# A change to a kernel

A Trainium2 kernel in raw Bass. Each change is traced through the code before it is run; then its result is given, and at the end why.

## The inputs

From the reference program:

~~~python
kernel_name = 'mk_conv_seq_d2_conv_nchw64_d1e6c0'
~~~

The reference program's inputs, by name, type and shape:

~~~text
x: float32 [16, 64, 128, 128]
L0_conv_lpf: float32 [7]
L1_conv_fg_w1: float32 [16, 64]
L1_conv_fg_w2: float32 [64, 16]
L1_conv_q_w: float32 [64, 64]
L1_conv_q_b: float32 [64]
L1_conv_sr1_w: float32 [64, 64, 8, 8]
L1_conv_sr1_b: float32 [64]
L1_conv_ln1_g: float32 [64]
L1_conv_ln1_b: float32 [64]
L1_conv_kv1_w: float32 [64, 128]
L1_conv_kv1_b: float32 [128]
L1_conv_sr2_w: float32 [64, 64, 16, 16]
L1_conv_sr2_b: float32 [64]
L1_conv_ln2_g: float32 [64]
L1_conv_ln2_b: float32 [64]
L1_conv_kv2_w: float32 [64, 128]
L1_conv_kv2_b: float32 [128]
L1_conv_dw_w: float32 [64, 1, 3, 3]
L1_conv_proj_w: float32 [64, 64]
L1_conv_proj_b: float32 [64]
~~~

## The kernel

This version passes the check below. Parts that the changes do not touch are left out, as marked.

~~~python
from contextlib import ExitStack
import numpy as np
import concourse.bass as bass
from concourse import mybir
F32 = mybir.dt.float32
BF16 = mybir.dt.bfloat16
ALU = mybir.AluOpType
ACT = mybir.ActivationFunctionType
AX = mybir.AxisListType
B, C, S = 16, 64, 128
NPIX = S * S
HALF = NPIX // 2
RANK = NPIX // 2
KH = 65
CK = 87
STEPS = 26
WAITS = 4
ORDER = [*range(33, 65), *range(33), *range(65, 128)]
AHEAD = 2
NP = 4
CUTS = [HALF * i // NP for i in range(NP + 1)]
MIDS = [a + int(0.44 * (b - a)) for a, b in zip(CUTS, CUTS[1:])]
SIGNED = sum(b - m for m, b in zip(MIDS, CUTS[1:]))
REMW = np.array([61, 62, 63, 64, 65, 66, 125, 126, 127])
REMY = np.array([128, 129, 130, 131, 132, 256, 257, 258, 259, 260])
BIG = 1.0e30
SMALL = {}
_off = 0
for _n, _w in (("ident", 128), ("pair", 128), ("ones64", 64), ("cdft", 128), ("sdft", 128), ("nsdft", 128),
               ("fdft", 128), ("edft", 128), ("swap", 128), ("phalf", 128),
               ("ut", 261), ("dt", 384), ("d0", 64), ("d1", 64), ("ur", 80), ("w1", 32), ("w2", 128), ("qw", 128), ("qb", 1),
               ("sr1b", 1), ("sr2b", 1), ("ln1g", 1), ("ln1b", 1), ("ln2g", 1), ("ln2b", 1),
               ("kv1w", 128), ("kv2w", 128), ("k1b", 1), ("v1b", 1), ("k2b", 1), ("v2b", 1),
               ("dw", 9), ("pw", 128)):
    SMALL[_n] = (_off, _w)
    _off += _w
NSMALL = _off
class Queue:
    def __init__(self, sem):
        self.sem, self.count, self.ops, self.seen = sem, 0, [], {}
    def wait(self, *tokens):
        for t in tokens:
            if t is not None and self.seen.get(t[0], 0) < t[1]:
                self.seen[t[0]] = t[1]
                self.ops.append(lambda e, t=t: e.wait_ge(t[0], t[1]))
    def do(self, fn, *tokens, inc=True):
        self.wait(*tokens)
        if not inc:
            self.ops.append(fn)
            return None
        self.count += 1
        self.ops.append(lambda e: fn(e).then_inc(self.sem, 1))
        return (self.sem, self.count)
    def dma(self, sem, n, out, in_, *tokens):
        self.wait(*tokens)
        self.ops.append(lambda e: e.dma_start(out, in_).then_inc(sem, 16))
        return (sem, 16 * n)
    def run(self, e):
        for op in self.ops:
            op(e)
def program(nc, xa, xb, lev, msel, xh, small, sr1w, sr2w, restw, out, nb=B):
    ctx = ExitStack()
    with ctx:
        def sb(name, shape, dt=F32):
            return ctx.enter_context(nc.sbuf_tensor(name, shape, dt))
        def sem(name):
            return ctx.enter_context(nc.semaphore(name))
        cst = sb("cst", [128, NSMALL])
        R5 = sb("R5", [128, 2048])
        R6 = sb("R6", [128, 8192])
        R1 = sb("R1", [128, 10240])
        R2 = sb("R2", [128, 8448])
        Z = sb("Z", [128, C, S])
        R4 = sb("R4", [128, 8448])
        W = sb("Wk", [128, 3072])
# ... lines 76 to 80 left out
        KST = sb("KST", [104, 4, 320], BF16)
        identb = sb("identb", [128, 128], BF16)
        ps = ctx.enter_context(nc.psum_tensor("ps", [128, 8, 512], F32))
        def c(name, rows=128):
            o, w = SMALL[name]
            return cst[0:rows, o:o + w]
# ... lines 87 to 91 left out
        XH = [(R4, R2)[k // 4][:, o:o + 1024].rearrange("p (c w) -> p c w", c=8)
              for k, o in enumerate([0, 1024, 2048, 3072, 4352, 5376, 6400, 7424])]
        RE = R1[:, 0:C * KH].rearrange("p (c k) -> p c k", c=C)
        IM = R1[:, C * KH:2 * C * KH].rearrange("p (c k) -> p c k", c=C)
        MAG = R4[:, 0:66 * C].rearrange("p (k c) -> p k c", c=C)
        GATE = R4[:, 66 * C:132 * C].rearrange("p (k c) -> p k c", c=C)
        MAGT = R2[:, 0:33 * 128]
        HID = R2[0:32, 33 * 128:66 * 128]
        XF = R2[:, 0:S * C].rearrange("p (w c) -> p w c", c=C)
        XFT = R4[:, 0:64 * S].rearrange("p (v h) -> p v h", h=S)
        PB = R1[:, :].rearrange("p (b k n) -> p b k n", b=2, k=10)
        T1 = [W[:, 261 * i:261 * i + 261] for i in range(2)]
        Y = [W[:, 522 + 522 * i:1044 + 522 * i].rearrange("p (j n) -> p j n", j=2) for i in range(2)]
        VT = [W[:, 1566 + 261 * i:1827 + 261 * i] for i in range(2)]
        YR = [W[0:80, 2088 + 261 * i:2349 + 261 * i] for i in range(2)]
        T1R = W[0:72, 2610:2871]
        dr = R4[0:80, 7296:8320].rearrange("p (k n) -> p k n", k=8)
        XR = [W[:, 2872 + 72 * i:2944 + 72 * i].rearrange("p (g w) -> p g w", g=8) for i in range(2)]
        V = [R4[0:CK, 4224 + 1536 * i:5760 + 1536 * i].rearrange("p (i g n) -> p i g n", i=3, g=4) for i in range(2)]
        S1 = [W[:, 512 * i:512 * i + 512].rearrange("p (g k) -> p g k", g=4) for i in range(2)]
        SQR = [W[:, 1024 + 260 * i:1284 + 260 * i].rearrange("p (g k) -> p g k", g=4) for i in range(2)]
        SQI = [W[:, 1544 + 260 * i:1804 + 260 * i].rearrange("p (g k) -> p g k", g=4) for i in range(2)]
        A1 = [W[:, 512 * i:512 * i + 512].rearrange("p (g k) -> p g k", g=4) for i in range(2)]
        A2 = [W[:, 1024 + 512 * i:1536 + 512 * i].rearrange("p (g k) -> p g k", g=4) for i in range(2)]
        RR = [W[:, 2048 + 512 * i:2560 + 512 * i] for i in range(2)]
        XS, XQ, XN, KK = (R2[0:64, 320 * i:320 * i + 320] for i in range(4))
        VS = R2[0:64, 1280:1664]
        KS = R2[0:64, 1664:2144].bitcast(BF16).rearrange("p (l k) -> p l k", l=3)
        VX = R2[:, 2944:3328].rearrange("p (b k) -> p b k", b=12)
        XP = R2[:, 2944:3264]
        VP1 = R2[0:64, 2144:2468].rearrange("p (a b) -> p a b", a=18)
        VP2 = R2[0:64, 2468:2568].rearrange("p (a b) -> p a b", a=10)
        QL = R2[:, 3328:4352].bitcast(BF16)
        TAP1 = R1[:, 0:2048].rearrange("p (t o) -> p t o", o=64)
        TAP2 = R1[:, 2048:10240].rearrange("p (t o) -> p t o", o=64)
        QH = R5[:, 0:1024].bitcast(BF16)
        QM = R5[:, 1024:2048].bitcast(BF16)
        QS = [R6[0:104, 4096 * i:4096 * i + 4096].bitcast(BF16)
              .rearrange("p (h n) -> p h n", h=4) for i in range(2)]
        QS.append(R2[0:104, 4352:8448].bitcast(BF16).rearrange("p (h n) -> p h n", h=4))
        MX = [R2[:, 2576 + 16 * i:2592 + 16 * i].rearrange("p (a b) -> p a b", a=4) for i in range(2)]
        M8 = [R2[:, 2608 + 16 * i:2624 + 16 * i].bitcast(BF16).rearrange("p (a b c) -> p a b c", a=4, c=2)
              for i in range(2)]
        RD = [R2[:, 2640 + 16 * i:2656 + 16 * i].rearrange("p (a b) -> p a b", a=4) for i in range(2)]
        RX = [R2[:, 512 * i:512 * i + 512] for i in range(2)]
        MR = [W[0:8, 2560 + 256 * i:2816 + 256 * i].bitcast(BF16) for i in range(2)]
        OR = [W[:, 512 * i:512 * i + 512] for i in range(2)]
        ON = W[:, 1024:1536]
        RS = [W[:, 1536 + 512 * i:2048 + 512 * i] for i in range(2)]
# ... lines 141 to 147 left out
        sems = [sem("s_pe"), sem("s_act"), sem("s_dve"), sem("s_pool")]
        def queues():
            return [Queue(x) for x in sems] + [Queue(None)]
        def load_next(sp, it, half, *after):
            src = (xa, xb)[half][bass.ds(it, 1), :, :, :].rearrange("a c t n -> (a t) c n")
            for t in range(2):
                tok = sp.dma(s_xc[half], t + 1, xc[64 * t:64 * t + 64, 4096 * half:4096 * half + 4096], src[t, :, :], *after)
            return tok
        def load_image(sp, it, k, *after):
            xr = xh[bass.ds(it, 1), :, :].rearrange("a h n -> (a h) n")
            return sp.dma(s_xh[k], 1, XH[k].rearrange("p c w -> p (c w)"), xr[:, 1024 * k:1024 * k + 1024], *after)
        def add_median(pool, k, *after):
            return pool.do(lambda e: e.tensor_tensor(
                XH[k], XH[k], sB[:, 8 * k:8 * k + 8].unsqueeze(2).to_broadcast([128, 8, 128]), ALU.add), *after)
        def load_rest(sp, *after):
            return sp.dma(s_dr, 1, R4[0:80, 7296:8320], restw, *after)
        def median(pe, act, dve, pool, t_xc, bank, bk, after):
# ... lines 165 to 185 left out
            for k in range(STEPS):
                mid = mids[:, k % 2:k % 2 + 1]
                b = dve.do(lambda e, k=k, mid=mid: e.tensor_tensor(mid, lo, hs[:, k + 1:k + 2], ALU.add), a, a2, up)
                for i in range(NP):
                    o0, o1, o2 = CUTS[i], MIDS[i], CUTS[i + 1]
                    a = dve.do(lambda e, i=i, o0=o0, o1=o1, mid=mid: e.tensor_scalar(
                        junk[:, 0:o1 - o0], xc[:, o0:o1], mid, None, ALU.is_le, ALU.add, accum_out=cnt[:, i:i + 1]),
                        b, *t_xc, after, free, a)
                    s_ = act.do(lambda e, i=i, o1=o1, o2=o2, mid=mid: e.activation(
                        junka[:, 0:o2 - o1], xc[:, o1:o2], ACT.Sign, bias=mid, scale=-1.0,
                        accum_out=cnt[:, NP + i:NP + i + 1]), b, *t_xc, after, free, s_)
                    if i == 0 and up is not None:
                        up = dve.do(lambda e: e.tensor_tensor(hi, hi, lift, ALU.min), up)
                    yield
                pe.do(lambda e: e.matmul(P0(NP), lhsT=c("pair"), rhs=cnt[:, 0:NP], start=True, stop=False),
                      a, s_, bk[0], inc=False)
                free = p = pe.do(lambda e: e.matmul(P0(NP), lhsT=c("phalf"), rhs=cnt[:, NP:2 * NP], start=False, stop=True))
                a = bk[0] = dve.do(lambda e: e.tensor_reduce(g, P0(NP), axis=AX.X, op=ALU.add), p)
# ... lines 204 to 225 left out
            a = dve.do(lambda e: e.tensor_reduce(pm[:, 0:1], mm, axis=AX.X, op=ALU.min), a)
            sw = pe.do(lambda e: e.transpose(ps[0:1, bank, 384:512], pm[:, 0:1], c("ident")), a, bk[0])
            a = bk[0] = dve.do(lambda e: e.tensor_copy(row[:, :], ps[0:1, bank, 384:512]), sw)
            a = dve.do(lambda e: e.tensor_tensor(row[:, 0:64], row[:, 0:64], row[:, 64:128], ALU.min), a)
# ... lines 230 to 237 left out
            a = dve.do(lambda e: e.tensor_scalar(q, q, -1.0, 0.0, ALU.mult, ALU.max), a)
            a = dve.do(lambda e: e.tensor_scalar(dg, c("ident", 64)[:, 0:64], q, None, ALU.mult), a)
            yield
            p = pe.do(lambda e: e.matmul(ps[:, bank, 448:512], lhsT=ones[:, :], rhs=dg, start=True, stop=True), a, bk[0])
            bk[0] = dve.do(lambda e: e.tensor_copy(sB[:, :], ps[:, bank, 448:512]), p)
            done.append(bk[0])
        done = []
        def loop(it):
# ... lines 246 to 248 left out
            BA, BC, BT = [0], [3, 4], [5]
            fA, fC, fT, fB, fD = [None] * len(BA), [None] * len(BC), [None] * len(BT), None, None
            bk7 = [None]
            tX, tA, tB, tC, tV, tZ, tR = {}, {}, {}, {}, {}, {}, {}
            freeT, freeY, freeV, freeVT, freeYR = [None] * 2, [None] * 2, [None] * 2, [None] * 2, [None] * 2
            done.clear()
            med = median(pe, act, dve, pool, t_xc, 7, bk7, None)
            def slot(n=1):
                for _ in range(n if open_[0] else 0):
                    next(med, None)
            def rest_in(r):
                k = r % 2
                for w0, w1, o in ((61, 67, 0), (125, 128, 6)):
                    tX[r] = pool.do(lambda e, w0=w0, w1=w1, o=o: e.tensor_copy(
                        XR[k][:, :, o:o + w1 - w0], XH[r][:, :, w0:w1]), tR.get(r - 2))
            def rest_up(r):
                p = pe.do(lambda e: e.matmul(ps[0:72, 7, 0:261], lhsT=XR[r % 2].rearrange("p g w -> p (g w)"), rhs=ut,
                                             start=True, stop=True), tX[r], bk7[0])
                bk7[0] = tR[r] = dve.do(lambda e: e.tensor_copy(T1R, ps[0:72, 7, 0:261]), p, tR.get(r - 1))
            def rest_up2(r):
                p = pe.do(lambda e: e.matmul(ps[0:80, 7, 0:261], lhsT=c("ur", 72), rhs=T1R, start=True, stop=True),
                          tR[r], bk7[0])
                bk7[0] = tR[r] = act.do(lambda e: e.activation(YR[r % 2], ps[0:80, 7, 0:261], ACT.Relu, scale=4.0),
                                        p, freeYR[r % 2])
            open_ = [False]
            for n in range(C + 6):
                open_[0] = n >= WAITS
                if n % 8 == 0 and n < C:
                    rest_in(n // 8)
                if n < C:
# ... lines 279 to 284 left out
                if 0 <= m < C:
                    k, vb, x = m % 2, (m // 4) % 2, m % len(BT)
                    for i in range(3):
                        p = pe.do(lambda e, i=i, k=k, x=x: e.transpose(ps[0:CK, BT[x], 128 * i:128 * i + 128],
                                                                       VT[k][:, CK * i:CK * i + CK], c("ident")),
                                  tC[m], fT[x], inc=i == 2)
                    freeVT[k] = p
                    tV[m] = fT[x] = dve.do(lambda e, m=m, vb=vb, x=x: e.tensor_copy(
                        V[vb][:, :, m % 4, :], ps[0:CK, BT[x], 0:384].rearrange("p (i n) -> p i n", i=3)), p, freeV[vb])
                m = n - 1
                if 0 <= m < C:
# ... lines 296 to 298 left out
                    for j in range(2):
                        p = pe.do(lambda e, j=j, k=k: e.matmul(ps[:, 1 + j, 0:261], lhsT=ut[:, 128 * j:128 * j + 128],
                                                               rhs=T1[k], start=True, stop=True), tA[m], fB, inc=j == 1)
                    freeT[k] = p
                    tB[m] = fB = act.do(lambda e, k=k: e.activation(Y[k], ps[:, 1:3, 0:261], ACT.Relu, scale=4.0),
# ... lines 304 to 307 left out
                m = n - 5
                if 0 <= m < C and m % 4 == 3:
                    gq, vb = m // 4, (m // 4) % 2
                    for i in range(3):
                        p = pe.do(lambda e, i=i, vb=vb: e.matmul(ps[:, 6, :], lhsT=dt[:, i, :], rhs=V[vb][:, i, :, :],
                                                                 start=i == 0, stop=i == 2), tV[m], fD, inc=i == 2)
                    freeV[vb] = p
                    tZ[gq] = fD = dve.do(lambda e, gq=gq: e.tensor_copy(
                        Z[:, 4 * gq:4 * gq + 4, :], ps[:, 6, :].rearrange("p (g w) -> p g w", g=4)), p, (s_out, 16))
                m = n - 2
                if 0 <= m < C:
                    k, r, x = m % 2, m // 8, m % len(BC)
                    for j in range(2):
                        o = slice(64 * j, 64 * j + 64)
                        pe.do(lambda e, k=k, j=j, o=o, x=x: e.matmul(ps[o, BC[x], 0:261], lhsT=c(f"d{j}"), rhs=Y[k][:, j, :],
                                                                start=True, stop=False), tB[m], tR[r], fC[x], inc=False)
                    for j in range(2):
                        o = slice(64 * j, 64 * j + 64)
                        p = pe.do(lambda e, k=k, m=m, r=r, o=o, x=x: e.matmul(ps[o, BC[x], 0:261], lhsT=dr[:, m % 8, o], rhs=YR[r % 2],
                                                                         start=False, stop=True), inc=j == 1)
                    freeY[k] = p
                    if m % 8 == 7:
                        freeYR[r % 2] = p
                    tC[m] = fC[x] = dve.do(lambda e, k=k, x=x: e.tensor_copy(VT[k], ps[:, BC[x], 0:261]), p, freeVT[k])
                slot(1 if n % 3 else 0)
            last_of = {1: fB, 2: fB, 6: fD, **dict(zip(BA, fA)), **dict(zip(BC, fC)), **dict(zip(BT, fT))}
            f1, fr, fi = ([last_of[b], last_of[b + 1]] for b in (0, 2, 4))
            lD = last_of[6]
# ... lines 336 to 338 left out
            for n in range(17):
                slot(1)
                if n < 16:
                    k = n % 2
                    for i in range(4):
                        p = pe.do(lambda e, n=n, i=i, k=k: e.matmul(
                            ps[:, k, 128 * i:128 * i + 128], lhsT=Z[:, 4 * n + i, :], rhs=c("fdft"),
                            start=True, stop=True), tZ[n], f1[k], inc=i == 3)
                    tS[n] = f1[k] = dve.do(lambda e, k=k: e.tensor_copy(
                        S1[k], ps[:, k, :].rearrange("p (g k) -> p g k", g=4)), p, freeS[k], freeT[0], freeT[1], freeY[0], freeY[1], freeVT[0], freeVT[1])
                m = n - 1
                if m >= 0:
# ... lines 351 to 353 left out
                    pe.do(lambda e, k=k, pr=pr: e.matmul(pr, lhsT=c("cdft"), rhs=S1[k][:, :, 0:65],
                                                         start=True, stop=False), tS[m], fr[k], fi[k], inc=False)
                    p1 = pe.do(lambda e, k=k, pr=pr: e.matmul(pr[:, :, 1:64], lhsT=c("sdft"), rhs=S1[k][:, :, 65:128],
                                                              start=False, stop=True))
                    pe.do(lambda e, k=k, pi=pi: e.matmul(pi, lhsT=c("nsdft"), rhs=S1[k][:, :, 0:65],
                                                         start=True, stop=False), inc=False)
                    p2 = pe.do(lambda e, k=k, pi=pi: e.matmul(pi[:, :, 1:64], lhsT=c("cdft"), rhs=S1[k][:, :, 65:128],
                                                              start=False, stop=True))
# ... lines 362 to 375 left out
            for grp in range(9):
                k = grp % 2
                np_ = 4 if grp < 8 else 1
                for i in range(np_):
                    p = pe.do(lambda e, grp=grp, i=i, k=k: e.transpose(
                        ps[:, 5 + k, 128 * i:128 * i + 128],
                        MAG[:, 2 * (4 * grp + i):2 * (4 * grp + i) + 2, :].rearrange("p k c -> p (k c)"),
                        c("ident")), tq, mz, bk[k], inc=i == np_ - 1)
                bk[k] = dve.do(lambda e, grp=grp, np_=np_, k=k: e.tensor_copy(
                    MAGT[:, 512 * grp:512 * grp + 128 * np_], ps[:, 5 + k, 0:128 * np_]), p, freeT[0], freeT[1], tX[7])
                tT.append(bk[k])
            lT = bk
            bk = [f1[0], f1[1]]
            tH = []
            for grp in range(9):
# ... lines 391 to 394 left out
                bk[k] = act.do(lambda e, grp=grp, k=k, w=w: e.activation(HID[:, 512 * grp:512 * grp + w],
                                                                         ps[0:32, k, 0:w], ACT.Gelu), p)
                tH.append(bk[k])
                slot(1)
            lH = bk
            bk = [fr[0], fr[1]]
            tG = None
            for grp in range(9):
                k, np_ = grp % 2, 4 if grp < 8 else 1
                for i in range(np_):
                    pp = 4 * grp + i
                    p = pe.do(lambda e, pp=pp, i=i, k=k: e.matmul(
                        ps[:, 2 + k, 128 * i:128 * i + 128], lhsT=HID[:, 128 * pp:128 * pp + 128], rhs=c("w2", 32),
                        start=True, stop=True), tH[grp], bk[k], inc=i == np_ - 1)
                tG = bk[k] = act.do(lambda e, grp=grp, np_=np_, k=k: e.activation(
                    GATE[:, 8 * grp:8 * grp + 2 * np_, :].rearrange("p k c -> p (k c)"),
# ... lines 411 to 418 left out
            for n in range(18):
# ... lines 420 to 425 left out
                    a3 = pool.do(lambda e, k=k, s4=s4: e.tensor_tensor(A1[k][:, :, 65:128], IM[:, s4, 1:64],
                                                                       gt[:, s4, 1:64], ALU.mult), tG, freeA[k], tI[n])
                    a4 = pool.do(lambda e, k=k, s4=s4: e.tensor_tensor(A2[k][:, :, 65:128], RE[:, s4, 1:64],
                                                                       gt[:, s4, 1:64], ALU.mult), tR[n])
                    tP[n] = (a1, a2, a3, a4)
                    if n == 7:
                        t_w1 = sp.dma(s_w1, 1, TAP1[:, :, :], sr1w, *tP[7])
                        t_w2[1] = sp.dma(s_w2[1], 1, TAP2[:, 33:65, :], sr2w[:, 33:65, :])
                m = n - 1
                if 0 <= m < 16:
                    k = m % 2
                    for i in range(4):
                        o = ps[:, k, 128 * i:128 * i + 128]
                        pe.do(lambda e, o=o, i=i, k=k: e.matmul(o, lhsT=A1[k][:, i, :], rhs=c("cdft"),
                                                                start=True, stop=False), *tP[m], bI[k], inc=False)
                        p = pe.do(lambda e, o=o, i=i, k=k: e.matmul(o, lhsT=A2[k][:, i, :], rhs=c("sdft"),
                                                                    start=False, stop=True), inc=i == 3)
                    freeA[k] = p
                    tRR[m] = bI[k] = act.do(lambda e, k=k: e.activation(RR[k], ps[:, k, :], ACT.Copy), p, freeR[k])
                m = n - 2
                if 0 <= m:
                    k = m % 2
                    p = pe.do(lambda e, k=k: e.matmul(ps[:, 2 + k, :], lhsT=c("edft"), rhs=RR[k],
                                                      start=True, stop=True), tRR[m], bJ[k])
                    freeR[k] = p
                    slot(1)
                    tX[m] = bJ[k] = dve.do(lambda e, m=m, k=k: e.tensor_tensor(
                        XF[:, :, 4 * m:4 * m + 4].rearrange("p w g -> p g w"),
                        ps[:, 2 + k, :].rearrange("p (g w) -> p g w", g=4), Z[:, 4 * m:4 * m + 4, :], ALU.add), p)
            lJ, lI = bJ, bI
            t_w2[0] = sp.dma(s_w2[0], 1, TAP2[:, 0:33, :], sr2w[:, 0:33, :], *tP[15])
            t_w2[2] = sp.dma(s_w2[2], 1, TAP2[:, 65:128, :], sr2w[:, 65:128, :])
            for _ in med:
                pass
            bk = [lT[0], lT[0], lT[1], done[0]]
            tF = []
            for grp in range(16):
                k = grp % 4
                for i in range(4):
                    v = 4 * grp + i
                    p = pe.do(lambda e, v=v, i=i, k=k: e.transpose(
                        ps[:, 4 + k, 128 * i:128 * i + 128], XF[:, 2 * v:2 * v + 2, :].rearrange("p w c -> p (w c)"),
                        c("ident")), tX[15], bk[k], inc=i == 3)
                o = XFT[:, 4 * grp:4 * grp + 4, :]
                src = ps[:, 4 + k, :].rearrange("p (v h) -> p v h", h=S)
                if k % 2:
                    bk[k] = act.do(lambda e, o=o, src=src: e.activation(o, src, ACT.Copy), p, a2, a4, tX[15])
                else:
                    bk[k] = dve.do(lambda e, o=o, src=src: e.tensor_copy(o, src), p, a2, a4, tX[15])
            lF = bk[2:4]
            NU = 8
            b6, b7 = lF[0], lF[1]
            tL, tN, tE, tQm, tU, tMD, tR1, tM8 = {}, {}, {}, {}, {}, {}, {}, {}
            freeU, freeP, freeOR, freeRS, freeMX, freeM8, freeON, freeRD = {}, [None] * 2, [None] * 2, [None] * 2, \
                [None] * 2, [None] * 2, None, [None] * 2
            oo, _ = SMALL["qw"]
            def stage(g, j):
                nonlocal b6
                v0, o = 16 * g + 4 * j, 512 * j
                p = pe.do(lambda e: e.matmul(ps[:, 6, :], lhsT=c("qw"), rhs=XFT[:, v0:v0 + 4, :], start=True, stop=True),
                          b6, lF[0], lF[1])
                gone = [tL[u][0] for u in (2 * g - 2, 2 * g - 1) if u >= 0]
                a = act.do(lambda e: e.activation(QH[:, o:o + 512], ps[:, 6, :], ACT.Identity, bias=c("qb")),
                           p, p1, *gone)
                r = RS[j % 2]
                a = b6 = dve.do(lambda e: e.scalar_tensor_tensor(r, ps[:, 6, :], c("qb"), QH[:, o:o + 512],
                                                                 ALU.add, ALU.subtract), a, freeRS[j % 2])
                a = pool.do(lambda e: e.tensor_copy(QM[:, o:o + 512], r), a, *gone)
                freeRS[j % 2] = pool.do(lambda e: e.tensor_tensor(QL[:, o:o + 512], r, QM[:, o:o + 512], ALU.subtract), a)
                tQm[g] = freeRS[j % 2]
            def load_unit(u, a=0, b=24):
                g, par, k = u // 2, u % 2, u % 3
                for n in range(a, b):
                    r, h = n // 4, n % 4
                    r0 = 64 * par + 16 * h
                    t_ = sp.dma(s_qs[k], 24 * (u // 3) + n + 1, QS[k][16 * r:16 * r + 16, h, :],
                                (QH, QH, QH, QM, QM, QL)[r][r0:r0 + 16, :], tQm[g], freeU.get(u - 3))
                tL[u] = (t_,)
            def maxima(u, s4, i):
                t = 4 * u + s4
                k, h0, blk_, bq = t % 2, 2 * (i % 2), i // 2, i % 2
                for r in range(2):
                    q = QS[u % 3][0:96, h0 + r, 512 * s4 + 128 * blk_:512 * s4 + 128 * blk_ + 128]
                    p = pe.do(lambda e, q=q, r=r: e.matmul(ps[:, 2 + 2 * bq + r, 0:320], lhsT=q, rhs=KST[0:96, h0 + r, :],
                                                           start=True, stop=True),
                              tL[u][0], tK, bM[bq], inc=r == 1)
                bM[bq] = dve.do(lambda e: e.tensor_reduce(MX[k][:, blk_, h0:h0 + 2],
                                                          ps[:, 2 + 2 * bq:4 + 2 * bq, 0:320], axis=AX.X, op=ALU.max), p)
            def split_max(u, s4):
                t = 4 * u + s4
                k = t % 2
                a = dve.do(lambda e: e.tensor_copy(M8[k][:, :, :, 0], MX[k]), *bM, freeM8[k])
                tM8[t] = dve.do(lambda e: e.tensor_tensor(M8[k][:, :, :, 1], MX[k], M8[k][:, :, :, 0], ALU.subtract), a)
            def lay_max(u, s4):
                nonlocal b6
                t = 4 * u + s4
                k, a = t % 2, tM8[t]
                pb = ps[:, 6, 0:256].bitcast(BF16)
                for i in range(4):
                    p = pe.do(lambda e, i=i: e.transpose(pb[0:8, 128 * i:128 * i + 128],
                                                         M8[k][:, i, :, :].rearrange("p a b -> p (a b)"), identb[:, :]),
                              a, b6, inc=i == 3)
                freeM8[k] = p
                a = b6 = act.do(lambda e: e.activation(MR[k], pb[0:8, :], ACT.Copy), p, tN.get(t - 2))
                n = 4 * (t // 2)
                for h in range(4):
                    n += 1
                    tN[t] = sp.dma(s_m[k], n, QS[u % 3][96:104, h, 512 * s4:512 * s4 + 512], MR[k], a, freeU.get(u - 3))
            def scores(t, w):
                u, s4, k, g2 = t // 4, t % 4, t % 2, w % 2
                if w < 8:
                    h, c0 = w // 2, 128 * (w % 2)
                    p = pe.do(lambda e: e.matmul(ps[:, g2, :], lhsT=KST[:, h, c0:c0 + 128],
                                                 rhs=QS[u % 3][:, h, 512 * s4:512 * s4 + 512], start=True, stop=True),
                              tN[t], tL[u][0], bS[g2])
                else:
                    for r in range(2):
                        h = 2 * (w - 8) + r
                        p = pe.do(lambda e, h=h, r=r: e.matmul(
                            ps[64 * r:64 * r + 64, g2, :], lhsT=KST[:, h, 256:320],
                            rhs=QS[u % 3][:, h, 512 * s4:512 * s4 + 512], start=True, stop=True), bS[g2], inc=r == 1)
                if w == 9:
                    freeU[u] = p
                tE[t] = bS[g2] = act.do(lambda e: e.activation(PB[:, k, w, :], ps[:, g2, :], ACT.Exp),
                                        p, freeP[k])
            def weigh(t, i):
                nonlocal b7
                k = t % 2
                for h in range(4):
                    src = 2 * h + i if i < 2 else 8 + h // 2
                    p = pe.do(lambda e, h=h, src=src: e.matmul(
                        ps[32 * h:32 * h + 32, 7, :], lhsT=VX[:, 4 * i + h, :], rhs=PB[:, k, src, :],
                        start=i == 0, stop=i == 2), tE[t], b7, tV, inc=i == 2 and h == 3)
                if i == 2:
                    freeP[k] = p
                    tU[t] = b7 = act.do(lambda e: e.activation(OR[k], ps[:, 7, :], ACT.Copy), p, freeOR[k])
            def denominators(t):
                nonlocal b6
                k = t % 2
                for i in range(4):
                    p = pe.do(lambda e, i=i: e.transpose(ps[:, 6, 128 * i:128 * i + 128], OR[k][:, 128 * i:128 * i + 128],
                                                         c("ident")), tU[t], b6, inc=i == 3)
                b6 = dve.do(lambda e: e.reciprocal(
                    RD[k], ps[:, 6, :].rearrange("p (a h d) -> p a h d", a=4, h=4)[:, :, :, 16]), p, tR1.get(t - 2))
                tR1[t] = pool.do(lambda e: e.tensor_copy(
                    RX[k].rearrange("p (a h d) -> p a h d", a=4, h=4), RD[k].unsqueeze(3).to_broadcast([128, 4, 4, 32])),
                    b6, freeRD[k], tK)
            def normalise(t):
                nonlocal b6
                k = t % 2
                for i in range(4):
                    p = pe.do(lambda e, i=i: e.transpose(ps[:, 6, 128 * i:128 * i + 128], RX[k][:, 128 * i:128 * i + 128],
                                                         c("ident")), tR1[t], b6, inc=i == 3)
                freeRD[k] = p
                freeOR[k] = tMD[t] = b6 = dve.do(lambda e: e.tensor_tensor(ON, OR[k], ps[:, 6, :], ALU.mult), p, freeON)
            def project_out(t):
                nonlocal b6, freeON
                u, s4 = t // 4, t % 4
                w0 = 2 * (16 * (u // 2) + 4 * s4) + u % 2
                for i in range(4):
                    p = pe.do(lambda e, i=i: e.matmul(ps[:, 6, 128 * i:128 * i + 128], lhsT=ON[:, 128 * i:128 * i + 128],
                                                      rhs=c("pw"), start=True, stop=True), tMD[t], b6, inc=i == 3)
                freeON = p
                zz = Z[:, :, w0:w0 + 7:2].rearrange("p c w -> p w c")
                b6 = dve.do(lambda e: e.tensor_tensor(
                    zz, ps[:, 6, :].rearrange("p (w c) -> p w c", w=4)[:, :, 0:64], zz, ALU.add), p)
                return b6
            def conv1():
                for n in range(32):
                    i, j, r = n // 4, n % 4, 64 * (n % 2)
                    p = pe.do(lambda e, n=n, i=i, j=j, r=r: e.matmul(
                        ps[r:r + 64, 0, 0:256].rearrange("p (a b) -> p a b", a=16), lhsT=TAP1[:, n, :],
                        rhs=XFT[:, j::4, i::8], start=n < 2, stop=n >= 30), *lF, lI[0], t_w1, inc=n == 31)
                return p
            def conv2(part):
                for x in range(32 * part, 32 * part + 32):
                    n = ORDER[x]
                    i, j, r = n // 8, n % 8, 64 * (x % 2)
                    p = pe.do(lambda e, n=n, i=i, j=j, r=r, x=x: e.matmul(
                        ps[r:r + 64, 1, 0:64].rearrange("p (a b) -> p a b", a=8), lhsT=TAP2[:, n, :],
                        rhs=XFT[:, j::8, i::16], start=x < 2, stop=x >= 126), lI[1],
                        t_w2[0 if n < 33 else 1 if n < 65 else 2], inc=x == 127)
                return p
            stage(0, 0)
# ... lines 610 to 632 left out
                b = dve.do(lambda e, s0=s0, s1=s1, n=n: e.tensor_scalar(
                    XN[:, s0:s1], XN[:, s0:s1], c(f"ln{n}g", 64), c(f"ln{n}b", 64), ALU.mult, ALU.add), a)
            tap = {}
            for i, (s0, s1, n, vp, w) in enumerate(segs):
                o, _ = SMALL[f"kv{n}w"]
                p = pe.do(lambda e, s0=s0, s1=s1, o=o, i=i: e.matmul(ps[0:64, 4 * i, s0:s1], lhsT=cst[0:64, o:o + 64],
                                                                rhs=XN[:, s0:s1], start=True, stop=True), b)
                a = dve.do(lambda e, s0=s0, s1=s1, n=n, i=i: e.tensor_scalar(
                    KK[:, s0:s1], ps[0:64, 4 * i, s0:s1], c(f"k{n}b", 64), 0.25, ALU.add, ALU.mult), p)
            for i, (s0, s1, n, vp, w) in enumerate(segs):
                o, _ = SMALL[f"kv{n}w"]
                p = pe.do(lambda e, s0=s0, s1=s1, o=o, i=i: e.matmul(ps[0:64, 4 * i + 1, s0:s1], lhsT=cst[0:64, o + 64:o + 128],
                                                                rhs=XN[:, s0:s1], start=True, stop=True), b)
                tap[i] = act.do(lambda e, s0=s0, s1=s1, n=n, vp=vp, w=w, i=i: e.activation(
                    vp[:, 1:w + 1, 1:w + 1], ps[0:64, 4 * i + 1, s0:s1].rearrange("p (a b) -> p a b", a=w),
                    ACT.Identity, bias=c(f"v{n}b", 64)), p, vz)
            a = dve.do(lambda e: e.tensor_copy(KS[:, 0, :], KK), a)
            a1 = dve.do(lambda e: e.tensor_tensor(XQ, KK, KS[:, 0, :], ALU.subtract), a)
            a = dve.do(lambda e: e.tensor_copy(KS[:, 1, :], XQ), a1)
            a = dve.do(lambda e: e.tensor_tensor(KS[:, 2, :], XQ, KS[:, 1, :], ALU.subtract), a)
            fK = [a, a]
            for h in range(4):
                for l in range(3):
                    p = pe.do(lambda e, h=h, l=l: e.matmul(ps[0:96, h % 2, 0:320], lhsT=selk[:, l, h, :],
                                                           rhs=KS[:, l, :], start=l == 0, stop=l == 2),
                              a, tap[1], fK[h % 2], inc=l == 2)
                tK = fK[h % 2] = act.do(lambda e, h=h: e.activation(KST[0:96, h, :], ps[0:96, h % 2, 0:320], ACT.Copy), p)
            for i, (s0, s1, n, vp, w) in enumerate(segs):
                dst = VS[:, 0:256] if n == "1" else VS[:, 256:320]
                dst = dst.rearrange("p (a b) -> p a b", a=w)
                o9, _ = SMALL["dw"]
                av, before = tap[i], [tap[1], tap[1]]
                for t9 in range(9):
                    dx, dy = t9 // 3, t9 % 3
                    sc = cst[0:64, o9 + 3 * dy + dx:o9 + 3 * dy + dx + 1]
                    win = vp[:, dx:dx + w, dy:dy + w]
                    part = (XS, XN)[t9 % 2][:, 0:w * w].rearrange("p (a b) -> p a b", a=w) if t9 else dst
                    m = pool.do(lambda e, part=part, win=win, sc=sc: e.tensor_scalar(part, win, sc, None, ALU.mult),
                                before[t9 % 2], av if t9 == 0 else None)
                    if t9:
                        m = before[t9 % 2] = pool.do(lambda e, dst=dst, part=part: e.tensor_tensor(dst, dst, part, ALU.add),
                                                     m, av)
                    av = m
            av = pool.do(lambda e: e.tensor_copy(VS[:, 320:384], VS[:, 256:320]), av)
            pe.wait(tK, (dve.sem, dve.count))
            bS, bM = [None, None], [None, None]
            for s4 in range(AHEAD):
                for i in range(8):
                    maxima(0, s4, i)
                split_max(0, s4)
                lay_max(0, s4)
            for i in range(3):
                p = pe.do(lambda e, i=i: e.transpose(ps[:, 7, 64 * i:64 * i + 64], VS[:, 128 * i:128 * i + 128],
                                                     c("ident", 64)[:, 0:64]), av, b7, inc=i == 2)
            a0 = [dve.do(lambda e: e.memset(VX[:, 0:8, 16:32], 1.0)), dve.do(lambda e: e.memset(VX[:, 8:12, :], 0.0)),
                  dve.do(lambda e: e.memset(VX[:, 0:8, 0:16], 0.0))]
            for r in range(2):
                a0.append(dve.do(lambda e, r=r: e.memset(VX[64 * r:64 * r + 64, 8 + r:12:2, 16:32], 1.0), *a0))
            for i in range(2):
                dve.do(lambda e, i=i: e.tensor_copy(
                    VX[:, 4 * i:4 * i + 4, 0:16], ps[:, 7, 64 * i:64 * i + 64].rearrange("p (h d) -> p h d", h=4)), p, *a0)
            for r in range(2):
                tV = dve.do(lambda e, r=r: e.tensor_copy(
                    VX[64 * r:64 * r + 64, 8 + r:12:2, 0:16],
                    ps[64 * r:64 * r + 64, 7, 128:192].rearrange("p (h d) -> p h d", h=4)[:, r::2, :]))
            b7 = tV
            load_unit(1)
            last, late, tH = None, None, {}
            NT = 4 * NU
            for t in range(NT + 2):
                u, s4 = t // 4, t % 4
                nu, ns = (t + AHEAD) // 4, (t + AHEAD) % 4
                live, prev, done2 = t < NT, 0 <= t - 1 < NT, t >= 2
                todo = [lambda i=i: maxima(nu, ns, i) for i in range(8)] if nu < NU and live else []
                stages = u // 2 + 1 if live and u % 2 == 0 and s4 in (1, 2) and u // 2 + 1 < 4 else 0
                def some():
                    if todo:
                        todo.pop(0)()
                for w in range(10):
                    if live:
                        scores(t, w)
                    if w == 0 and late:
                        split_max(*late)
                    if w < 8:
                        some()
                    if w == 1 and prev:
                        weigh(t - 1, 0)
                    if w == 1 and late:
                        lay_max(*late)
                    if w == 2 and done2:
                        normalise(t - 2)
                    if w == 3 and prev:
                        weigh(t - 1, 1)
                    if w == 4 and done2:
                        last = project_out(t - 2)
                    if w == 6 and prev:
                        weigh(t - 1, 2)
                    if w in (5, 7) and stages:
                        stage(stages, 2 * s4 - 2 + (w - 5) // 2)
                    if w == 9 and prev:
                        denominators(t - 1)
                    if w == 9 and live and u == 6:
                        for k in (2 * s4, 2 * s4 + 1):
                            tH[k] = load_image(sp, it, k, tQm[3], freeU[5])
                        if s4 == 3:
                            t_dr = load_rest(sp)
                    if w == 9 and live and u == 7:
                        if s4 == 0:
                            t_a = load_next(sp, it, 0, freeU[6])
                        for k in (2 * s4, 2 * s4 + 1):
                            add_median(pool, k, tH[k], done[0])
                    if w == 9 and live:
                        if u % 2 == 0 and s4 == 3 and u + 2 < NU:
                            load_unit(u + 2, 0, 12)
                        if u % 2 and s4 == 0 and u + 1 < NU:
                            load_unit(u + 1, 12, 24)
                        if u % 2 and s4 and u + 2 < NU:
                            load_unit(u + 2, 8 * s4 - 8, 8 * s4)
                late = (nu, ns) if nu < NU and live else None
            sp.wait(t_dr, t_a, last)
            sp.ops.append(lambda e: e.sem_clear(s_out))
            sp.ops.append(lambda e: e.dma_start(ob.rearrange("a h n -> (a h) n"),
                                                Z[:, :, :].rearrange("p c w -> p (c w)")).then_inc(s_out, 16))
        def finish():
            with nc.Block() as blk:
                blk.sync(lambda e: sp.run(e))
                blk.gpsimd(lambda e: pool.run(e))
                blk.scalar(lambda e: act.run(e))
                blk.vector(lambda e: dve.run(e))
                blk.tensor(lambda e: pe.run(e))
        def clear(*more):
            for q in sems + s_xh + s_qs + s_m + s_w2 + s_xc + [s_w1, s_dr, *more]:
                nc.sync.sem_clear(q)
            nc.all_engine_barrier()
        pe, act, dve, pool, sp = queues()
        t_c = sp.dma(s_c, 1, cst[:, :], small)
        t_l = sp.dma(s_w1, 1, R2[0:64, 0:1152], lev)
        t_l2 = sp.dma(s_w2[0], 1, R2[96:104, 2000:3280], msel)
        t_xc = [load_next(sp, B - 2, 0), load_next(sp, B - 1, 1)]
        t_xh = [load_image(sp, B - 1, k) for k in range(8)]
        t_r = load_rest(sp)
        dve.do(lambda e: e.tensor_copy(selk[:, :, :, :].rearrange("p a b c -> p (a b c)"), R2[0:64, 0:1152]), t_l)
        dve.do(lambda e: e.tensor_copy(KST[96:104, :, :].rearrange("p a b -> p (a b)"), R2[96:104, 2000:3280]), t_l2)
        dve.do(lambda e: e.tensor_copy(identb[:, :], c("ident")), t_c)
        o1 = dve.do(lambda e: e.memset(ones[:, :], 1.0))
        dve.ops.append(lambda e: e.memset(st[:, 60:61], 0.0).then_inc(s_out, 16))
        pe.wait(t_c, o1)
        done.clear()
        for _ in median(pe, act, dve, pool, t_xc, 7, [None], None):
            pass
        for k in range(8):
            add_median(pool, k, t_xh[k], done[0], t_r)
        again = Queue(None)
        sp.wait(done[0])
        sp.ops.append(lambda e: e.sem_clear(s_xc[0]))
        load_next(again, B - 1, 0)
        again.wait((s_xc[0], 32))
        sp.ops.append(again.run)
        finish()
        clear(s_c)
# ... lines 793 to 798 left out
def host_layout(inp):
    g = {k[8:] if k.startswith("L") else k: np.asarray(v) for k, v in inp.items()}
    sm = np.zeros((128, NSMALL), np.float32)
    def put(name, a, r0=0):
        o, w = SMALL[name]
        sm[r0:r0 + a.shape[0], o:o + a.shape[1]] = a
    n = np.arange(128)
    ang = 2 * np.pi * np.outer(n, n) / 128
    r = 1 / np.sqrt(128.0)
    put("ident", np.eye(128))
    put("pair", (n[:, None] % 64 == n[None, :] % 64) * 1.0)
    put("ones64", np.full((64, 64), 1 / 64))
# ... lines 811 to 850 left out
    put("qb", np.tile(g["q_b"], 2).reshape(128, 1))
# ... lines 852 to 859 left out
    def taps(w, k):
        return np.ascontiguousarray(w.reshape(64, 64, k, k // 2, 2).transpose(4, 1, 2, 3, 0).reshape(128, k * k // 2, 64))
# ... lines 862 to 873 left out
def kernel(**inputs):
    import concourse.bacc as _bacc
    from concourse.bass_utils import run_bass_kernel_spmd as _run
    nc = _bacc.Bacc("TRN2", target_bir_lowering=False, num_devices=1)
    arrays = host_layout(inputs)
    args = [nc.dram_tensor(k, a.shape, F32, kind="ExternalInput").ap() for k, a in arrays.items()]
    args.append(nc.dram_tensor("out_dram", (B, S, C * S), F32, kind="ExternalOutput").ap())
    program(nc, *args)
    r = _run(nc, [arrays], core_ids=[0])
    return np.ascontiguousarray(r.results[0]["out_dram"].reshape(B, S, C, S).transpose(0, 2, 1, 3))
~~~

## The check

Each version is built for the chip and then run in the instruction-level simulator with its race detector on. The run must end, and the outputs must be finite and agree with the reference within bounds. A version can fail by a data race, a semaphore race, a deadlock, NaN or inf, wrong values, a read of memory that it has not written, or a refusal by the build. The simulator fills memory that was never written with NaN and refuses most reads of bytes that still belong to an earlier tile.

## Change 1, to the kernel above

~~~diff
--- before.py
+++ after.py
@@ -14,12 +14,12 @@
 KH = 65
 CK = 87
 STEPS = 26
-WAITS = 4
+WAITS = 6
 ORDER = [*range(33, 65), *range(33), *range(65, 128)]
 AHEAD = 2
 NP = 4
 CUTS = [HALF * i // NP for i in range(NP + 1)]
-MIDS = [a + int(0.44 * (b - a)) for a, b in zip(CUTS, CUTS[1:])]
+MIDS = [a + int(0.46 * (b - a)) for a, b in zip(CUTS, CUTS[1:])]
 SIGNED = sum(b - m for m, b in zip(MIDS, CUTS[1:]))
 REMW = np.array([61, 62, 63, 64, 65, 66, 125, 126, 127])
 REMY = np.array([128, 129, 130, 131, 132, 256, 257, 258, 259, 260])
@@ -474,6 +474,7 @@
                     bk[k] = dve.do(lambda e, o=o, src=src: e.tensor_copy(o, src), p, a2, a4, tX[15])
             lF = bk[2:4]
             NU = 8
+            tV = None
             b6, b7 = lF[0], lF[1]
             tL, tN, tE, tQm, tU, tMD, tR1, tM8 = {}, {}, {}, {}, {}, {}, {}, {}
             freeU, freeP, freeOR, freeRS, freeMX, freeM8, freeON, freeRD = {}, [None] * 2, [None] * 2, [None] * 2, \
@@ -511,6 +512,23 @@
                               tL[u][0], tK, bM[bq], inc=r == 1)
                 bM[bq] = dve.do(lambda e: e.tensor_reduce(MX[k][:, blk_, h0:h0 + 2],
                                                           ps[:, 2 + 2 * bq:4 + 2 * bq, 0:320], axis=AX.X, op=ALU.max), p)
+            def values():
+                nonlocal b7, tV
+                for i in range(3):
+                    p = pe.do(lambda e, i=i: e.transpose(ps[:, 7, 64 * i:64 * i + 64], VS[:, 128 * i:128 * i + 128],
+                                                         c("ident", 64)[:, 0:64]), av, b7, inc=i == 2)
+                a0 = [dve.do(lambda e: e.memset(VX[:, 0:8, 16:32], 1.0)), dve.do(lambda e: e.memset(VX[:, 8:12, :], 0.0)),
+                      dve.do(lambda e: e.memset(VX[:, 0:8, 0:16], 0.0))]
+                for r in range(2):
+                    a0.append(dve.do(lambda e, r=r: e.memset(VX[64 * r:64 * r + 64, 8 + r:12:2, 16:32], 1.0), *a0))
+                for i in range(2):
+                    dve.do(lambda e, i=i: e.tensor_copy(
+                        VX[:, 4 * i:4 * i + 4, 0:16], ps[:, 7, 64 * i:64 * i + 64].rearrange("p (h d) -> p h d", h=4)), p, *a0)
+                for r in range(2):
+                    tV = dve.do(lambda e, r=r: e.tensor_copy(
+                        VX[64 * r:64 * r + 64, 8 + r:12:2, 0:16],
+                        ps[64 * r:64 * r + 64, 7, 128:192].rearrange("p (h d) -> p h d", h=4)[:, r::2, :]))
+                b7 = tV
             def split_max(u, s4):
                 t = 4 * u + s4
                 k = t % 2
@@ -681,21 +699,6 @@
                     maxima(0, s4, i)
                 split_max(0, s4)
                 lay_max(0, s4)
-            for i in range(3):
-                p = pe.do(lambda e, i=i: e.transpose(ps[:, 7, 64 * i:64 * i + 64], VS[:, 128 * i:128 * i + 128],
-                                                     c("ident", 64)[:, 0:64]), av, b7, inc=i == 2)
-            a0 = [dve.do(lambda e: e.memset(VX[:, 0:8, 16:32], 1.0)), dve.do(lambda e: e.memset(VX[:, 8:12, :], 0.0)),
-                  dve.do(lambda e: e.memset(VX[:, 0:8, 0:16], 0.0))]
-            for r in range(2):
-                a0.append(dve.do(lambda e, r=r: e.memset(VX[64 * r:64 * r + 64, 8 + r:12:2, 16:32], 1.0), *a0))
-            for i in range(2):
-                dve.do(lambda e, i=i: e.tensor_copy(
-                    VX[:, 4 * i:4 * i + 4, 0:16], ps[:, 7, 64 * i:64 * i + 64].rearrange("p (h d) -> p h d", h=4)), p, *a0)
-            for r in range(2):
-                tV = dve.do(lambda e, r=r: e.tensor_copy(
-                    VX[64 * r:64 * r + 64, 8 + r:12:2, 0:16],
-                    ps[64 * r:64 * r + 64, 7, 128:192].rearrange("p (h d) -> p h d", h=4)[:, r::2, :]))
-            b7 = tV
             load_unit(1)
             last, late, tH = None, None, {}
             NT = 4 * NU
@@ -711,6 +714,8 @@
                 for w in range(10):
                     if live:
                         scores(t, w)
+                    if t == 0 and w == 8:
+                        values()
                     if w == 0 and late:
                         split_max(*late)
                     if w < 8:
@@ -719,18 +724,18 @@
                         weigh(t - 1, 0)
                     if w == 1 and late:
                         lay_max(*late)
+                    if w == 3 and prev:
+                        weigh(t - 1, 1)
                     if w == 2 and done2:
                         normalise(t - 2)
-                    if w == 3 and prev:
-                        weigh(t - 1, 1)
                     if w == 4 and done2:
                         last = project_out(t - 2)
                     if w == 6 and prev:
                         weigh(t - 1, 2)
+                    if w == 9 and prev:
+                        denominators(t - 1)
                     if w in (5, 7) and stages:
                         stage(stages, 2 * s4 - 2 + (w - 5) // 2)
-                    if w == 9 and prev:
-                        denominators(t - 1)
                     if w == 9 and live and u == 6:
                         for k in (2 * s4, 2 * s4 + 1):
                             tH[k] = load_image(sp, it, k, tQm[3], freeU[5])
~~~

### Trace

1. The hunks in order.
   - `WAITS` 4 → 6: shifts the first `slot` call in the conv phase, touching the interleaving of `median` with bank 7 (`bk7`).
   - `MIDS` 0.44 → 0.46: changes the DVE/ACT split of `xc`, the widths of `junk` and `junka`, and `SIGNED`.
   - `tV = None` added after `NU = 8`: a Python name.
   - `values()` added: reads `VS` (R2 1280:1664), writes bank 7 and `VX` (R2 2944:3328).
   - The inline block of the same instructions is removed from before `load_unit(1)`.
   - `values()` is called at `t == 0 and w == 8`, after `scores(0, 8)`.
   - `weigh(t - 1, 1)` and `normalise`, then `denominators` and `stage`, swap text positions.

2. `WAITS`. `open_[0] = n >= WAITS` now first opens at n=6. With `slot(1 if n % 3 else 0)`, the lost trips are n=4 and n=5. Could the median be left unfinished? `for _ in med: pass` drains it before `bk = [lT[0], lT[0], lT[1], done[0]]`, so `done[0]` exists. The lost steps move to later slots or to that drain.

3. Could a shifted step hit bank 7 while `rest_up` holds it? `rest_up` waits `bk7[0]` and then sets it to its own reading copy. `rest_up2` does the same through ACT. The median gets the same list as `bk`. Its printed step issues the two matmuls with `bk[0]`, then `a = bk[0] = dve.do(... tensor_reduce ...)`, with no `yield` between write and read. The later printed transpose and `sB` matmul are paired with their copies the same way. Partly left out: `median`. In the printed parts no bank 7 content is live across a yield, so the shift is harmless. Can a new interleaving deadlock? Apart from DMA counts already requested, each token is returned by an instruction emitted earlier, and each queue runs in emission order. The waits therefore point backwards in one total order, with no cycle.

4. `MIDS`. `HALF` = 8192 and `NP` = 4, so `CUTS` = 0, 2048, 4096, 6144, 8192. Old split: int(901.12) = 901 and 1147. New: int(942.08) = 942 and 1106. `MIDS` = 942, 2990, 5038, 7086. DVE reads `xc[:, o0:o1]` (942 columns), ACT reads `xc[:, o1:o2]` (1106), and each pair covers its 2048 exactly once. `SIGNED` goes from 4588 to 4424 by its own formula. Is the count still right? The sign sum is converted by `phalf`, with an offset that must come from `SIGNED`. That use lies in the left-out part (`host_layout` or `median`), but the constant is derived rather than typed.

5. Does `junk[:, 0:942]` fit? Its declaration is left out, so its width is not shown. `junka` only shrinks, 1147 to 1106. `junk` grows by 41 columns. No printed line contradicts 942, and the verdict does not rest on an assumed limit. The per-instruction data dependencies are unchanged: `a` chains the DVE counts, `s_` the ACT counts.

6. Python scope. `values` says `nonlocal b7, tV`; both are bound in `loop` (`b6, b7 = lF[0], lF[1]`, `tV = None`). `tV` was earlier a dict, used as `tV[m]` in token positions evaluated during the conv phase. Is the dict read after it is set to None? The printed conv lines all precede it. `weigh` reads `tV` at call time and is first called at t=1 (`prev` requires t-1 ≥ 0). `values()` ran at t=0, so it sees a token. `av` is read at call time: the last binding is the pool copy `VS[:, 320:384]`, emitted before the main loop. Closed.

7. The moved PE part: three transposes into bank 7 columns 0:192 with `av, b7`. Who used bank 7 last? The XFT transposes, copied out by ACT as `lF[1]`, which is `b7`. Between the old and new places, PE emits `scores(0, 0..8)` into banks 0 and 1, and `maxima(0, 2, i)` for i=0..7 (`nu, ns` = 0, 2) into banks 2..5. `late` is None at t=0, so there is no `lay_max`; `stage` needs s4 in (1, 2). Nothing touches bank 7.

8. Is `VS` still intact at t=0, w=8? R2 columns 1280:1664. `RX` covers 0:1024 and is first written by `denominators(0)` at t=1, w=9. `MX` starts at 2576, `M8` at 2608, `RD` at 2640, `QL` at 3328. `load_unit(1)` fills `QS[1]` in R6. `load_unit(2)`, into R2 4352:8448, comes at t=3. No writer reaches `VS` before the transposes read it.

9. The removed block carried a PE wait on `av`. Did something between the two places depend on it? The early scores read `KST` and `QS`, guarded by `pe.wait(tK, ...)`, `tN[0]` and `tL[0][0]`. Their Exp writes `PB` in R1, where TAP1 and TAP2 lived; those were read by PE conv matmuls. The Exp waits a later PE count, and the Trainium skill's TensorE page states that MATMULs start and complete in program order. The pool's depthwise work touches only R2 columns below 2568 and `cst`. So no early instruction needed `av`.

10. Later users: the pool's `RX` writes overlay `XS`, `XQ` and `XN`, which the depthwise convolution used. `denominators(0)` depends on `tU[0]`, hence on `weigh(0, ·)`, hence on `tV`, hence on the values transposes and `av`. The chain survives.

11. The DVE part: memsets of `VX`, then copies out of bank 7. Old contents of those columns are `XP`, from the earlier left-out section. The memsets now stand behind eight more `maxima` reductions, each waiting on a later PE count, so the overwrite only moves later. Inside `values`, the two 1.0 memsets wait `*a0` of the three memsets. The first copy waits `p` and all of `a0`; the later copies follow on a queue that has met those waits, and the copies write disjoint `VX` blocks (0:4, 4:8, then 8:12 by half). Engines and operand shapes are those of the removed lines, so no new form reaches the build; DVE reads one PSUM tensor per copy.

12. Does a reader see all of `VX`? `weigh(0, 0)` at t=1, w=1 waits `tE[0], b7, tV`, with `b7 = tV` the last copy. VectorE is strict FIFO per the Trainium skill's PSUM page, and the final count comes after every earlier copy's increment. Bank 7 is then overwritten by `weigh` only after `tV`, so reader and writer do not collide.

13. Hang at the new place? PE waits `av`. The pool chain needs `tap[0]` and `tap[1]` from ACT, emitted before `tK`. ACT then does Exps, which wait only on already issued PE scores. DVE's copy waits the third transpose, which PE issues before `scores(0, 9)`. No backward need appears. `s_qs` and `s_m` counts are unaffected, since no DMA moved.

14. The swapped pairs: w==2 and w==3 exclude each other, as do w==9 and w in (5, 7). One pass of w takes only one of each pair, so emission is identical.

15. Weighing. The riskiest new access is the late read of `VS` with the late fill of `VX`. It is closed by `av, b7` on the transposes and by `tE[t], b7, tV` in `weigh`, with no intervening writer of R2 1280:1664. The residue is the unseen width of `junk` and the unseen use of `SIGNED`. The forecast is a pass.

Verdict before the run: it passes the check (chance of passing: 90 in 100).

### Result

The version passed the check.

## Why change 1 passed

A near version failed with a data race:

~~~text
RaceCondition: Single-core race (core 0)
WRITE(R2) without proper synchronization with prior op READ(R2) which is Pool instruction #209, but this WRITE is only synchronized with Pool instructions through #204.
Prior Instruction I-1971 :  PL TensorCopy wait:S[s_act]>=327 out=[dt.float32@R2_set:[[8448, 128], [1, 512]]] in=[dt.float32@R2_set+2640:[[8448, 128], [1, 16], [0, 32]]]  update:S[s_pool]++1
Current Instruction I-4997 : DVE Reciprocal wait:S[s_pe]>=522 out=[dt.float32@R2_set+2640:[[8448, 128], [1, 16]]] in=[dt.float32@ps_set+3088:[[4096, 128], [32, 16]]]  update:S[s_dve]++1
~~~

From that version to this one:

~~~diff
--- before.py
+++ after.py
@@ -721,6 +721,4 @@
                     if w < 8:
                         some()
-                    if w == 0 and done2:
-                        denominators(t - 2)
                     if w == 1 and prev:
                         weigh(t - 1, 0)
@@ -729,14 +727,14 @@
                     if w == 3 and prev:
                         weigh(t - 1, 1)
+                    if w == 2 and done2:
+                        normalise(t - 2)
                     if w == 4 and done2:
-                        normalise(t - 2)
-                    if w == 5 and done2:
                         last = project_out(t - 2)
                     if w == 6 and prev:
                         weigh(t - 1, 2)
+                    if w == 9 and prev:
+                        denominators(t - 1)
                     if w in (5, 7) and stages:
                         stage(stages, 2 * s4 - 2 + (w - 5) // 2)
-                    if w == 9 and prev:
-                        denominators(t - 1)
                     if w == 9 and live and u == 6:
                         for k in (2 * s4, 2 * s4 + 1):
~~~

It holds because the deferred value fill keeps its ordering. `values()` still hands `av, b7` to its transposes, and every `weigh` waits on `tE[t], b7, tV`. Between the old and new places only banks 0 to 5 are used, and no printed line writes `VS` (R2 1280:1664).

The reordered pairs were the other place to break. The conditions `w == 2`/`w == 3` and `w == 9`/`w in (5, 7)` exclude each other, so `denominators` is still emitted once per tile.

The near version shows why once matters. It also had `if w == 0 and done2: denominators(t - 2)`, beside `denominators(t - 1)` at `w == 9`. Tile t was therefore handled twice: at iteration t+1, then again at t+2. The message's Pool TensorCopy reads `R2_set+2640`, which is `RD[0]`; the later DVE Reciprocal writes the same 16 columns. That Reciprocal waits only for `p` and `tR1.get(t - 2)`, the copy two tiles back, which for tile 0 is `None` and so no wait at all. It does not wait for the first copy of its own tile: synchronised through #204, not #209. The wait `s_act>=327` on the copy fits `tK`, so tile 0 is likely.

With one call per tile, `tR1.get(t - 2)` names the last reader of `RD[k]`. The rule, that the write of `RD[k]` must be synchronised with its latest reader, comes from the message; the buffers come from the code.

The trace in hindsight. The forecast was right. Steps 7, 8 and 12 decided the moved block; step 14 decided the reordering, and with it the single `denominators` call per tile, though the trace never traced the `RD` reuse by name.

Step 10 is false in "`XS`, `XQ` and `XN`, which the depthwise convolution used": its scratch is `(XS, XN)`; `XQ` serves the key split, and `RX` (0:1024) also overlays `KK` at 960:1024. Step 11's "Old contents of those columns are `XP`" overreaches: `XP` is 2944:3264, `VX` runs to 3328.

Steps 3, 4, 5, 7 and 11 leaned partly on left-out lines. The pass settles for the simulator the `junk` width and the use of `SIGNED`; nothing about the chip.

To carry over. When calls in a pipelined loop are moved or swapped, count how often each stage is emitted per tile: a wait on the token of tile t-2 alone protects a two-slot buffer only while no tile writes the same columns again after its own read of them.
